# A change to a kernel

A Trainium2 kernel in raw Bass. Each change is traced through the code before it is run; then its result is given, and at the end why.

## The inputs

The reference program's inputs, by name, type and shape:

~~~text
x: float32 [2, 1024, 256]
ctx_1024: float32 [2, 64, 256]
g_xattn: float32 [1]
g_ffn: float32 [1]
L0_xattn_Wq: float32 [256, 16, 64]
L0_xattn_bq: float32 [16, 64]
L0_xattn_Wk: float32 [256, 16, 64]
L0_xattn_bk: float32 [16, 64]
L0_xattn_Wv: float32 [256, 16, 64]
L0_xattn_bv: float32 [16, 64]
L0_xattn_Wo: float32 [16, 64, 256]
L0_xattn_bo: float32 [256]
L0_ffn_W_gate_router: float32 [256, 8]
L0_ffn_expert_bias: float32 [8]
L0_ffn_Wg: float32 [8, 256, 192]
L0_ffn_Wu: float32 [8, 256, 192]
L0_ffn_Wd: float32 [8, 192, 256]
L0_ffn_Wg_s: float32 [256, 192]
L0_ffn_Wu_s: float32 [256, 192]
L0_ffn_Wd_s: float32 [192, 256]
~~~

## The kernel

This version passes the check below. Parts that the changes do not touch are left out, as marked.

~~~python
from contextlib import ExitStack
import concourse.bass as bass
from concourse import mybir
F32 = mybir.dt.float32
F32R = mybir.dt.float32r
I32 = mybir.dt.int32
U32 = mybir.dt.uint32
ALU = mybir.AluOpType
ACT = mybir.ActivationFunctionType
AX_X = mybir.AxisListType.X
P = 128
B, SEQ, D = 2, 1024, 256
# ... lines 13 to 17 left out
E, F = 8, 192
# ... lines 19 to 22 left out
T = TOKENS // P
TB = SEQ // P
TOPK = 2
SLOT_TILES = (TOKENS * TOPK + E * (P - 1)) // P
Q = SLOT_TILES + 1
RING = 4
TURNS = 2
# ... lines 30 to 37 left out
PLANE = 4
# ... lines 39 to 44 left out
def flamingo_layer(nc, x, ctx_kv, g_xattn, g_ffn, Wq, bq, Wk, bk, Wv, bv, Wo, bo,
                   W_router, expert_bias, Wg, Wu, Wd, Wg_s, Wu_s, Wd_s, out):
    stack = ExitStack()
    with stack:
        def sb(name, shape, dt=F32):
            return stack.enter_context(nc.sbuf_tensor(name, shape, dt))
# ... lines 51 to 57 left out
        plane = [AB_free[:, k, 1, :].rearrange("p (t d) -> p t d", d=D) for k in range(TOPK)]
# ... lines 59 to 99 left out
        xn2 = sb("xn2", [P, KEEP, ROW])
        xn2T_hi = [sb(f"xn2T_hi{q}", [P, KC, P], F32R) for q in range(2)]
        xn2T_lo = [sb(f"xn2T_lo{q}", [P, KC, P], F32R) for q in range(2)]
        tanh_g = sb("tanh_g", [P, F])
        gate_act = sb("gate_act", [P, F])
        hid = sb("hid", [P, 2 * P])
        late_hid = sb("late_hid", [P, T, F])
        hT_hi, hT_lo = pT_lo[:, 0:2, :], pT_lo[:, 2, :]
        iota_e = sb("iota_e", [P, E])
        iota_q = sb("iota_q", [P, Q])
        base_tiles = sb("base_tiles", [P, E])
        upper_f = late_hid[:, 0, 0:P]
        upper = sb("upper", [P, P], F32R)
        ones_r = sb("ones_r", [P, P], F32R)
        before = sb("before", [P, E, E])
        expert_b = sb("expert_b", [P, E])
        exp_neg = sb("exp_neg", [P, T, E])
        choice = sb("choice", [P, 4, E])
        top = sb("top", [P, 4, E])
        top_e = sb("top_e", [P, 4, E], U32)
        pair_row = sb("pair_row", [P, T])
        hot = sb("hot", [P, T, TOPK, E])
        hot_val = sb("hot_val", [P, T, TOPK, E])
        mask = sb("mask", [P, T, E], F32R)
        carry = sb("carry", [P, E], F32R)
        slot_i = sb("slot_i", [P, T, TOPK], I32)
        score = sb("score", [P, T, E])
        picked = sb("picked", [P, T, TOPK])
        weight = sb("weight", [P, T, TOPK])
        den = sb("den", [P, T])
        count_i = sb("count_i", [P, E], I32)
        start_prod = sb("start_prod", [P, E, E])
        start_f = sb("start_f", [P, E])
        gap = sb("gap", [P, E])
        tile_e = sb("tile_e", [P, Q])
        tile_gap = sb("tile_gap", [1, Q, E])
        tile_off = sb("tile_off", [1, Q])
# ... lines 137 to 143 stand in the diff
        sct_idx = [sb(f"sct_idx{k}", [P, 1], I32) for k in range(2 * RING)]
        y_sb = [probs[:, k * D:(k + 1) * D] for k in range(RING)]
        xg = [probs[:, RING * D + k * ROW:RING * D + (k + 1) * ROW] for k in range(RING - 1)]
        xg.append(pT_hi[:, :, :].rearrange("p c s -> p (c s)")[:, 0:ROW].bitcast(F32))
        fold = ExitStack()
        def fb(name, shape, dt=F32):
            return fold.enter_context(nc.sbuf_tensor(name, shape, dt))
        Wk_sb = fb("Wk_sb", [P, KC, H * DH])
        Wq_sb = fb("Wq_sb", [P, KC, H * DH])
        Wv_sb = fb("Wv_sb", [P, KC, H * DH])
        Wo_sb = fb("Wo_sb", [P, HP, D])
        WqT = fb("WqT", [P, HP, D])
        ctx_sb = fb("ctx_sb", [P, D])
        ctxT = fb("ctxT", [P, KC, P])
        bias_rows = fb("bias_rows", [3 * HP, P])
        bias_cols = fb("bias_cols", [P, 3 * HP])
        vT = fb("vT", [P, HP, B, P])
        raw_sh = fb("raw_sh", [P, KC, 2 * F + E])
        raw_ds = fb("raw_ds", [FH, 2, D])
        fold.close()
        W_hi = sb("W_hi", [P, E * KC, 2 * F], F32R)
        W_lo = sb("W_lo", [P, E * KC, 2 * F], F32R)
        raw_buf = [sb(f"raw_buf{q}", [P, 4 * D]) for q in range(2)]
        raw_w = [r[:, 0:KC * 2 * F].rearrange("p (k f) -> p k f", k=KC) for r in raw_buf]
        raw_d = [r[:, :].rearrange("p (e k d) -> p e k d", k=2, d=D) for r in raw_buf]
        Wd_hi, Wd_lo = [AB[:, 0, :, :].rearrange("p x (c d) -> p (x c) d", d=D) for AB in (AB_hi, AB_lo)]
        CHUNKS = T // 2
        bank = [stack.enter_context(nc.psum_tensor(f"bank{i}", [P, 512], F32)) for i in range(2, 8)]
        scores_ps = stack.enter_context(nc.psum_tensor("scores_ps", [P, HK], F32))
        pT_ps = bank[0:2]
        att_ps, xT_ps, h_ps, hy_ps = bank[2], bank[3], bank[4], bank[5]
        route = bank[5]
# ... lines 176 to 182 stand in the diff
        late_ps = [[att_ps, scores_ps[:, 0:512], scores_ps[:, 512:1024]][z % 3] if z < NB else sum_ps[z - NB] for z in range(T)]
        diag = [late_hid[:, n, 0:P] for n in range(2 * (T - NB))]
        gT_ps = [bank[3], bank[2]]
        eh_ps = [bank[4], scores_ps[:, 0:512]]
        ehT_ps = [bank[5], scores_ps[:, 512:1024]]
        ey_ps = [bank[0], bank[1]]
        rows_dram = nc.dram_tensor("rows_dram", [(PAD_TILE + 1) * P, ROW], F32, kind="Internal").ap()
        routed_dram = nc.dram_tensor("routed_dram", [TOPK * TOKENS, D], F32, kind="Internal").ap()
        ld_ctx = sem("ld_ctx")
        ld_k = [sem(f"ld_k{g}") for g in range(2)]
        ld_q = [sem(f"ld_q{g}") for g in range(2)]
        ld_x = [sem(f"ld_x{n}") for n in range(3)]
        ld_v = sem("ld_v")
        v_done = sem("v_done")
        ld_o = sem("ld_o")
        ld_misc = sem("ld_misc")
        zeroed = sem("zeroed")
        ld_sh = sem("ld_sh")
        ld_d = [sem("ld_d0"), sem("ld_d1")]
        pool_held = sem("pool_held")
        const_route = sem("const_route")
        route_step = sem("route_step")
        upper_done = sem("upper_done")
        mask_done = sem("mask_done")
        payload_done = sem("payload_done")
        rank_ps_done = sem("rank_ps_done")
        slot_done = sem("slot_done")
        carry_done = sem("carry_done")
        count_ps_done = sem("count_ps_done")
        pad_ready = sem("pad_ready")
        rows_put = [sem(f"rows_put{r}") for r in range(KEEP)]
        pads_put = sem("pads_put")
        filled = [sem(f"filled{s}") for s in range(REGION - FIRST + 1)]
        tile_row_done = sem("tile_row_done")
        tile_src_done = sem("tile_src_done")
        wd_hi_done = sem("wd_hi_done")
        wd_lo_done = sem("wd_lo_done")
# ... lines 220 to 234 left out
        plane0_loaded = [sem(f"plane0_loaded{c}") for c in range(T // PLANE)]
        plane1_loaded = [sem(f"plane1_loaded{c}") for c in range(T // PLANE)]
# ... lines 237 to 240 left out
        chunk_turns_done = sem("chunk_turns_done")
# ... lines 242 to 308 left out
        def token_loop(step, between=lambda t: None, first=1):
            for t in range(first, T):
                between(t)
                step(t, t % 2)
        def expert_loop(eng, step):
            turns = (SLOT_TILES - 5 - 2 * RING) // (TURNS * RING)
            for j in range(-4, 2 * RING):
                step(j, j % (TURNS * RING), None)
            with eng.Fori(0, turns) as i:
                for k in range(TURNS * RING):
                    step(TURNS * RING * (i + 1) + k, k, i)
            for j in range(TURNS * RING * (turns + 1), SLOT_TILES + 2):
# ... lines 321 to 327 left out
        def in_tiles(j):
            return not isinstance(j, int) or 0 <= j < SLOT_TILES
# ... lines 330 to 333 left out
        def after(eng, s, n):
            if not isinstance(n, int) or n > 0:
# ... lines 336 to 340 left out
        def load_plane(eng, k, t, n, loaded):
            rows = routed_dram[t * TOPK * P:(t + n) * TOPK * P, :].rearrange("(t p k) d -> p t k d", p=P, k=TOPK)
            eng.dma_start(plane[k][:, t:t + n, :], rows[:, :, k, :]).then_inc(loaded, 16)
        def fill_first(eng):
            eng.wait_ge(pad_ready, 3)
            eng.dma_start(rows_dram[PAD_TILE * P:(PAD_TILE + 1) * P, :], pad_rows[:, :]).then_inc(pads_put, 16)
            for e in range(E):
                area = rows_dram[e * REGION * P:(e * REGION + FIRST) * P, :]
                eng.dma_start(area.rearrange("(p r) d -> p r d", r=FIRST),
                              pad_rows[:, :].unsqueeze(1).to_broadcast([P, FIRST, ROW])).then_inc(filled[0], 16)
        def fill_next(eng, s):
            areas = rows_dram[0:PAD_TILE * P, :].rearrange("(e s p) d -> s p e d", s=REGION, p=P)
            eng.dma_start(areas[FIRST - 1 + s], pad_rows[:, :].unsqueeze(1).to_broadcast([P, E, ROW])).then_inc(filled[s], 16)
        block = stack.enter_context(nc.Block())
        @block.sync
        def _(sp):
# ... lines 357 to 361 left out
            for j, b_in in enumerate((bq, bk, bv)):
# ... lines 363 to 380 left out
            fill_first(sp)
            sp.wait_ge(B_done, HP)
            sp.wait_ge(wsh_done, 1)
            sp.wait_ge(wsh_hi_done, 2)
            for e in range(E):
                q = e % 2
                after(sp, w_lo_done, e - 1)
                for half, W in enumerate((Wg, Wu)):
                    sp.dma_start(raw_w[q][:, :, half * F:(half + 1) * F],
                                 W[e:e + 1, :, :].rearrange("o (k p) f -> p (o k) f", p=P)).then_inc(raw_loaded[q], 16)
            for n in range(4):
                if n < 2:
                    sp.wait_ge(w_lo_done, E - 1 + n)
                else:
                    sp.wait_ge(wd_lo_done, 2 * (n - 1))
                sp.dma_start(raw_d[n % 2][:, :, 0, :], Wd[2 * n:2 * n + 2, 0:FA, :].rearrange("e p d -> p e d")).then_inc(ld_d[n % 2], 16)
                for p in range(2):
                    sp.dma_start(raw_d[n % 2][p * FB:(p + 1) * FB, :, 1, :],
                                 Wd[2 * n:2 * n + 2, FA:F, :].rearrange("e p d -> p e d")).then_inc(ld_d[n % 2], 16)
                if n == 1:
                    for s in range(1, REGION - FIRST + 1):
                        fill_next(sp, s)
            src_regs = [sp.alloc_register(f"src{r}") for r in range(RING)]
            sources = []
            turns = []
            def turn_values(row):
                return [sp.value_load(row[:, r:r + 1], min_val=16, max_val=16 * (SLOT_TILES // RING + 1))
                        for r in range(RING)]
            sp.wait_ge(tile_src_done, 1)
            for r in range(KEEP):
                sp.wait_ge(rows_put[r], 16 * TOPK * T // KEEP)
            sp.wait_ge(pads_put, 16)
            def expert_step(j, k, i):
                n = j + RING
                if k % RING == 0 and in_tiles(n):
                    sp.load(src_regs, tile_src[0:1, bass.ds(n, RING)])
                    sources[:] = [sp.snap(r, min_val=0, max_val=PAD_TILE * P) for r in src_regs]
# ... lines 418 to 432 stand in the diff
                        sp.wait_ge(late_added, NB)
                    load_plane(sp, k, c * PLANE, PLANE, (plane1_loaded if k else plane0_loaded)[c])
            for c in range(4, NB // 2):
                sp.wait_ge(plane1_added, 2 * (c + 1))
                store(sp, c)
            for r in range(RING):
                sp.wait_ge(scattered[r], 16 * len(range(r, SLOT_TILES, RING)))
            sp.wait_ge(out_stored, 16 * (T // 2))
        @block.gpsimd
        def _(pool):
            nc.gpsimd.memset(ident[:, :], 0.0).then_inc(const_step, 1)
            nc.gpsimd.memset(minus_half[:, :], -0.5).then_inc(const_step, 1)
            nc.gpsimd.memset(eps_col[:, :], LN_EPS).then_inc(const_step, 1)
            nc.gpsimd.memset(minus_one[:, :], -1.0).then_inc(const_step, 1)
            nc.gpsimd.memset(half_row[:, :], 0.5).then_inc(const_half, 1)
            pool.wait_ge(const_step, 4)
            nc.gpsimd.affine_select(out=ident[:, :], in_=ident[:, :], compare_op=ALU.not_equal, fill=1.0,
                                    base=0, pattern=[[-1, P]], channel_multiplier=1).then_inc(const_step, 1)
            for c in range(2):
                nc.gpsimd.memset(prob[c][:, :], 0.0).then_inc(zeroed, 1)
            pool.wait_ge(const_step, 5)
            pool.wait_ge(zeroed, 2)
            nc.gpsimd.memset(vT[:, :, :, :], 0.0).then_inc(zeroed, 1)
            nc.gpsimd.iota(iota_e[:, :], [[1, E]], base=0, channel_multiplier=0,
                           allow_small_or_imprecise_dtypes=True).then_inc(const_route, 1)
            nc.gpsimd.iota(base_tiles[:, :], [[REGION, E]], base=0, channel_multiplier=0,
                           allow_small_or_imprecise_dtypes=True).then_inc(const_route, 1)
            nc.gpsimd.iota(iota_q[:, :], [[1, Q]], base=0, channel_multiplier=0,
                           allow_small_or_imprecise_dtypes=True).then_inc(const_route, 1)
            nc.gpsimd.memset(xn2[:, :, D:ROW], 0.0).then_inc(pad_ready, 1)
            nc.gpsimd.memset(pad_rows[:, :], 0.0).then_inc(pad_ready, 1)
            pool.wait_ge(pad_ready, 2)
            nc.gpsimd.iota(pair_row[:, :], [[TOPK * P, T]], base=0, channel_multiplier=TOPK,
                           allow_small_or_imprecise_dtypes=True).then_inc(const_route, 1)
            nc.gpsimd.memset(pad_rows[:, D + TOPK:D + TOPK + 1], FAR).then_inc(pad_ready, 1)
            nc.gpsimd.iota(before[:, :, :], [[-1, E], [1, E]], base=0, channel_multiplier=0,
# ... lines 469 to 472 left out
            nc.gpsimd.memset(ones_r[:, :].bitcast(F32), 1.0).then_inc(const_route, 1)
            nc.gpsimd.memset(upper_f, 1.0).then_inc(const_route, 1)
            pool.wait_ge(const_route, 9)
            nc.gpsimd.affine_select(out=upper_f, in_=upper_f, compare_op=ALU.is_gt, fill=0.0,
                                    base=0, pattern=[[1, P]], channel_multiplier=-1).then_inc(const_route, 1)
            def norm_factors(b):
                ts = slice(*NORMS[b])
                pool.wait_ge(mv1_done, NORMS[b][1])
                nc.gpsimd.tensor_scalar(ve1[:, ts], mv1[:, ts, 1], LN_EPS, None, ALU.add).then_inc(ln1_step, 1)
# ... lines 482 to 484 left out
                nc.gpsimd.tensor_tensor(shift1[:, ts], mv1[:, ts, 0], rstd1[:, ts], ALU.mult).then_inc(ln1_step, 1)
                pool.wait_ge(ln1_step, 4 * b + 3)
                nc.gpsimd.tensor_scalar(shift1[:, ts], shift1[:, ts], -1.0, 1.0, ALU.mult, ALU.add).then_inc(ln1_step, 1)
# ... lines 488 to 498 left out
            def hidden(v):
# ... lines 500 to 502 left out
                nc.gpsimd.tensor_tensor(gate_act[:, :], tanh_g[:, :], late_hid[:, v, :], ALU.mult).then_inc(gact_done, 1)
                pool.wait_ge(gact_done, v + 1)
                nc.gpsimd.tensor_tensor(late_hid[:, v, :], gate_act[:, :], late_hid[:, v + 1, :], ALU.mult).then_inc(hid_done, 1)
# ... lines 506 to 514 left out
            def put_tile(t, pair=range(TOPK)):
# ... lines 516 to 519 left out
            def second_norm(w):
                pool.wait_ge(mv2_done, w + 1)
                after(pool, xn2_done, w)
                nc.gpsimd.tensor_tensor(ve2[:, :], mv2[:, 1:2], eps_col[:, :], ALU.add).then_inc(ln2_step, 1)
                nc.gpsimd.tensor_tensor(neg_mean2[:, :], mv2[:, 0:1], minus_one[:, :], ALU.mult).then_inc(ln2_step, 1)
# ... lines 525 to 527 left out
                nc.gpsimd.tensor_tensor(shift2[:, :], neg_mean2[:, :], rstd2[:, :], ALU.mult).then_inc(ln2_step, 1)
            def step(t, q):
# ... lines 530 to 539 left out
                if inside(m):
                    pool.wait_ge(inv_done, m + 1)
                    pr = prob[1 - q][:, :].rearrange("p (h k) -> p h k", k=KV)
                    nc.gpsimd.tensor_tensor(pr, pr, row_inv[:, :].unsqueeze(2).to_broadcast([P, H, KV]),
                                            ALU.mult).then_inc(norm_done, 1)
# ... lines 545 to 565 left out
            token_loop(step, between, first=-3)
# ... lines 567 to 569 left out
            def late_add(z):
                pool.wait_ge(late_read, z + 1)
                nc.gpsimd.tensor_tensor(x_sb[:, z, :], late_out[:, z, :], x_sb[:, z, :], ALU.add).then_inc(late_added, 1)
            def expert_step(j, k, i):
                s = j - 2
                ks = (k - 2) % RING
                if in_tiles(s):
                    pool.wait_ge(ycopy_done, s + 1)
                    pool.sem_inc(pool_held, 1)
                    nc.gpsimd.indirect_dma_start(routed_dram[:, :], bass.IndirectOffsetOnAxis(ap=sct_idx[(k - 2) % (2 * RING)][:, 0:1], axis=0),
                                                 y_sb[ks][:, :], None, bounds_check=TOPK * TOKENS - 1,
                                                 oob_is_err=False).then_inc(scattered[ks], 16)
                if isinstance(j, int):
# ... lines 583 to 586 left out
        def _(act):
            def norm_x(n):
                for b, (a, _) in enumerate(NORMS):
# ... lines 590 to 624 left out
            def high_x(u):
                act.wait_ge(xT_done, u + 1)
                after(act, scores_done, u - 1)
                nc.scalar.activation(xnT_hi[u % 2][:, :, :], xT_ps[:, 0:D].rearrange("p (k s) -> p k s", k=KC),
# ... lines 629 to 661 left out
            def second_norm(w):
                act.wait_ge(ln2_step, 4 * w + 4)
                after(act, rows_put[w % KEEP], 16 * TOPK * (w // KEEP))
                nc.scalar.activation(xn2[:, w % KEEP, D + TOPK:D + TOPK + 1], pair_row[:, w:w + 1], ACT.Copy)
# ... lines 666 to 688 left out
            def high_xn2(w, q):
                act.wait_ge(x2T_done, w + 1)
                after(act, h_done, w - 1)
                nc.scalar.activation(xn2T_hi[q][:, :, :], xT_ps[:, 0:D].rearrange("p (k s) -> p k s", k=KC),
# ... lines 693 to 740 left out
            def expert_step(j, k, i):
# ... lines 742 to 748 left out
                if isinstance(j, int) and j == -1:
# ... lines 750 to 755 left out
                if isinstance(j, int) and j == SLOT_TILES:
                    late_hidden(NB)
                    late_hidden(NB + 1)
                if isinstance(j, int) and j == SLOT_TILES + 1:
# ... lines 760 to 769 left out
                n = j - (SLOT_TILES - 2 * (T - NB) + 1) if isinstance(j, int) else -1
# ... lines 771 to 787 left out
        def _(dve):
            dve.wait_ge(ctxT_ps, 1)
            nc.vector.tensor_copy(ctxT[:, :, :], bank[0][:, 0:KC * P].rearrange("p (k s) -> p k s", k=KC)).then_inc(ctxT_done, 1)
            nc.vector.tensor_scalar(bias_cols[:, 0:HP], bank[0][:, 256:256 + HP], DH ** -0.5 / D, None, ALU.mult).then_inc(ctxT_done, 1)
            nc.vector.tensor_copy(bias_cols[:, HP:3 * HP], bank[0][:, 256 + HP:256 + 3 * HP]).then_inc(ctxT_done, 1)
            dve.wait_ge(ctxT_done, 3)
            for j in range(HP // 2):
                dve.wait_ge(wqT_ps, j + 1)
                nc.vector.tensor_reduce(q_sum[:, 2 * j:2 * j + 2], bank[j][:, :].rearrange("p (c d) -> p c d", c=2),
                                        AX_X, ALU.add).then_inc(q_sum_done, 1)
                dve.wait_ge(q_sum_done, j + 1)
                nc.vector.scalar_tensor_tensor(out=q_beta[:, 2 * j:2 * j + 2], in0=q_sum[:, 2 * j:2 * j + 2],
                                               scalar=-DH ** -0.5 / D, in1=bias_cols[:, 2 * j:2 * j + 2],
                                               op0=ALU.mult, op1=ALU.add).then_inc(q_beta_done, 1)
            dve.wait_ge(zeroed, 2)
            for g in range(NG):
                dve.wait_ge(kv_ps, g + 1)
                for p in range(2):
                    rows = slice(64 * p, 64 * p + 64)
                    nc.vector.tensor_tensor(kT[g][rows, :, p, :], bank[4 + g][rows, :].rearrange("q (c s) -> q c s", c=GC),
                                            bias_cols[rows, HP + g * GC:HP + (g + 1) * GC].unsqueeze(2).to_broadcast([64, GC, P]),
                                            ALU.add).then_inc(kv_done, 1)
# ... lines 810 to 823 left out
            def finish_v(g):
# ... lines 825 to 827 left out
                for p in range(2):
                    rows = slice(64 * p, 64 * p + 64)
                    nc.vector.tensor_tensor(vT[rows, pairs, :, 64 * p:64 * p + 64],
                                            bank[4 + g][rows, :].rearrange("q (c b k) -> q c b k", b=B, k=KV),
                                            bias_cols[rows, 2 * HP + g * GC:2 * HP + (g + 1) * GC].unsqueeze(2).unsqueeze(3)
                                            .to_broadcast([64, GC, B, KV]), ALU.add).then_inc(kv_done, 1)
            def B_low(pairs):
                dve.wait_ge(gates_done, 2)
                for c in pairs:
                    dve.wait_ge(B_hi_done, c + 1)
                    nc.vector.scalar_tensor_tensor(out=B_lo[:, :, c, :],
                                                   in0=B_BANKS[c][:, :].rearrange("p (b d) -> p b d", b=B),
                                                   scalar=tgate[:, 0:1], in1=B_hi[:, :, c, :].bitcast(F32),
                                                   op0=ALU.mult, op1=ALU.subtract).then_inc(B_done, 1)
            dve.wait_ge(const_step, 5)
            steps = [0]
            def chain(ins):
                steps[0] += 1
                ins.then_inc(route_step, 1)
                dve.wait_ge(route_step, steps[0])
            def choose(b):
# ... lines 849 to 851 left out
                first = e_at[:, 0:g * TOPK].rearrange("p (t k) -> p t k", k=TOPK)
                dve.wait_ge(logit_done, z)
                chain(nc.vector.tensor_scalar(part, exp_neg[:, a:z, :], 1.0, None, ALU.add))
                chain(nc.vector.reciprocal(part, part))
                chain(nc.vector.tensor_tensor(choice[:, 0:g, :], part,
                                              expert_b[:, :].unsqueeze(1).to_broadcast([P, g, E]), ALU.add))
                for t in range(g):
                    largest = nc.vector.max(top[:, t, :], choice[:, t, :])
                chain(largest)
                for t in range(g):
                    index = nc.vector.max_index(top_e[:, t, :], top[:, t, :], choice[:, t, :])
                chain(index)
                nc.vector.tensor_tensor(first[:, :, 0], top_e[:, 0:g, 0], top_e[:, 0:g, 1], ALU.min)
                chain(nc.vector.tensor_tensor(first[:, :, 1], top_e[:, 0:g, 0], top_e[:, 0:g, 1], ALU.max))
                chain(nc.vector.tensor_tensor(hot[:, a:z, :, :], iota_e[:, :].unsqueeze(1).unsqueeze(1).to_broadcast([P, g, TOPK, E]),
                                              first.unsqueeze(3).to_broadcast([P, g, TOPK, E]), ALU.is_equal))
                r = a % KEEP
                n = min(g, KEEP - r)
                after(dve, rows_put[(z - 1) % KEEP], 16 * TOPK * ((z - 1) // KEEP))
                put = nc.vector.tensor_copy(xn2[:, r:r + n, D:D + TOPK], first[:, 0:n, :])
                if n < g:
                    put = nc.vector.tensor_copy(xn2[:, 0:g - n, D:D + TOPK], first[:, n:g, :])
                put.then_inc(payload_done, 1)
                with nc.allow_low_precision(reason="sums of zeros and ones"):
                    nc.vector.tensor_reduce(mask[:, a:z, :], hot[:, a:z, :, :].rearrange("p t k e -> p t e k"),
                                            AX_X, ALU.add).then_inc(mask_done, 1)
            def place(b, last=False):
                a, z = BATCHES[b]
                g = z - a
                rank = rank_at[:, 0:g * E].rearrange("p (t e) -> p t e", e=E)
                dve.wait_ge(rank_ps_done, b + 1)
                chain(nc.vector.tensor_tensor(hot_val[:, a:z, :, :], hot[:, a:z, :, :],
                                              rank.unsqueeze(2).to_broadcast([P, g, TOPK, E]), ALU.mult))
                with nc.allow_low_precision(reason="row numbers, whole and under 2 ** 15"):
                    nc.vector.tensor_reduce(slot_i[:, a:z, :], hot_val[:, a:z, :, :], AX_X, ALU.add).then_inc(slot_done, 1)
                if last:
                    return
                dve.wait_ge(mask_done, b + 1)
                chain(nc.vector.tensor_reduce(part_ps, mask[:, a:z, :].bitcast(F32).rearrange("p t e -> p e t"), AX_X, ALU.add))
                nc.vector.tensor_tensor(carry[:, :], part_ps, carry[:, :].bitcast(F32), ALU.add).then_inc(carry_done, 1)
                dve.wait_ge(carry_done, b + 2)
            def tables():
                chain(nc.vector.tensor_scalar(count_i[:, :], count_ps, float(P - 1), None, ALU.add))
                chain(nc.vector.tensor_scalar(count_i[:, :], count_i[:, :], P.bit_length() - 1, None, ALU.logical_shift_right))
                chain(nc.vector.tensor_copy(ctiles_ps, count_i[:, :]))
                chain(nc.vector.tensor_tensor(tiles_ps, ctiles_ps, base_tiles[:, :], ALU.subtract))
                chain(nc.vector.tensor_tensor(start_prod[:, :, :], before[:, :, :],
                                              tiles_ps.unsqueeze(1).to_broadcast([P, E, E]), ALU.mult))
                chain(nc.vector.tensor_reduce(start_f[:, :], start_prod[:, :, :], AX_X, ALU.add))
                chain(nc.vector.tensor_tensor(end_ps, tiles_ps, start_f[:, :], ALU.add))
                nc.vector.tensor_scalar(gap[:, :], tiles_ps, -1.0, float(REGION), ALU.mult, ALU.add)
                chain(nc.vector.tensor_tensor(cmp_ps, iota_q[:, :].unsqueeze(2).to_broadcast([P, Q, E]),
                                              end_ps.unsqueeze(1).to_broadcast([P, Q, E]), ALU.is_ge))
                chain(nc.vector.tensor_tensor(tile_gap[:, :, :], cmp_ps[0:1, :, :],
                                              gap[0:1, :].unsqueeze(1).to_broadcast([1, Q, E]), ALU.mult))
                chain(nc.vector.tensor_reduce(tile_off[:, :], tile_gap[:, :, :], AX_X, ALU.add))
# ... lines 908 to 920 stand in the diff
                nc.vector.scalar_tensor_tensor(out=gate_act[:, :], in0=tanh_g[:, :], scalar=1.0, in1=h_ps[:, 0:F],
                                               op0=ALU.add, op1=ALU.mult).then_inc(gact_done, 1)
                dve.wait_ge(gact_done, v + 1)
                nc.vector.tensor_tensor(late_hid[:, v, :], gate_act[:, :], h_ps[:, F:2 * F], ALU.mult).then_inc(hid_done, 1)
            def stacked_low(low, high, ps):
                nc.vector.tensor_tensor(low, ps[:, 0:P], high[:, 0, :].bitcast(F32), ALU.subtract)
                return nc.vector.tensor_tensor(high[FB:P, 1, :], ps[FB:P, P:2 * P], high[FB:P, 1, :].bitcast(F32), ALU.subtract)
            def low_xn2(w, q):
                dve.wait_ge(x2T_hi_done, w + 1)
                nc.vector.tensor_tensor(xn2T_lo[q][:, :, :], xT_ps[:, 0:D].rearrange("p (k s) -> p k s", k=KC),
                                        xn2T_hi[q][:, :, :].bitcast(F32), ALU.subtract).then_inc(x2T_lo_done, 1)
            def second_norm(t):
                dve.wait_ge(att_done, t + 1)
                dve.wait_ge(xn_done, t + 1)
                nc.vector.tensor_tensor(x_sb[:, t, :], att_ps[:, 0:D], x_sb[:, t, :], ALU.add).then_inc(x2_done, 1)
                dve.wait_ge(x2_done, t + 1)
                after(dve, mv2_done, t)
                nc.vector.bn_stats(stats2[:, :], x_sb[:, t, :]).then_inc(stats2_done, 1)
                dve.wait_ge(stats2_done, t + 1)
                after(dve, ln2_step, 4 * t)
                nc.vector.bn_aggr(mv2[:, :], stats2[:, :]).then_inc(mv2_done, 1)
            by_head = scores_ps[:, :].rearrange("p (h k) -> p h k", k=KV)
            def low_x(u):
                dve.wait_ge(xT_hi_done, u + 1)
                nc.vector.tensor_tensor(xnT_lo[u % 2][:, :, :], xT_ps[:, 0:D].rearrange("p (k s) -> p k s", k=KC),
                                        xnT_hi[u % 2][:, :, :].bitcast(F32), ALU.subtract).then_inc(xT_lo_done, 1)
            def low_p(t):
                for h in range(2):
                    dve.wait_ge(pT_hi_done, 2 * t + h + 1)
                    nc.vector.tensor_tensor(pT_lo[:, 4 * h:4 * h + 4, :], pT_ps[h][:, :].rearrange("p (c s) -> p c s", c=4),
                                            pT_hi[:, 4 * h:4 * h + 4, :].bitcast(F32), ALU.subtract).then_inc(pT_lo_done, 1)
            def sum_rows(m):
                dve.wait_ge(exp_done, m + 1)
                after(dve, inv_done, m)
                nc.vector.tensor_reduce(row_sum[:, :], prob[m % 2][:, :].rearrange("p (h k) -> p h k", k=KV),
                                        AX_X, ALU.add).then_inc(sum_done, 1)
                dve.wait_ge(sum_done, m + 1)
                after(dve, norm_done, m)
                nc.vector.reciprocal(row_inv[:, :], row_sum[:, :]).then_inc(inv_done, 1)
            def max_rows(u):
                dve.wait_ge(scores_done, u + 1)
                after(dve, sub_done, u)
                nc.vector.tensor_reduce(row_max[:, :], by_head, AX_X, ALU.max).then_inc(max_done, 1)
            def subtract(u):
                dve.wait_ge(max_done, u + 1)
                after(dve, pT_done, 2 * u - 2)
                nc.vector.tensor_tensor(prob[u % 2][:, :].rearrange("p (h k) -> p h k", k=KV), by_head,
                                        row_max[:, :].unsqueeze(2).to_broadcast([P, H, KV]),
                                        ALU.subtract).then_inc(sub_done, 1)
            def step(t, q):
# ... lines 971 to 973 left out
                for b, (_, z) in enumerate(BATCHES[:MOVED]):
# ... lines 975 to 993 left out
                for b, (_, z) in enumerate(BATCHES):
# ... lines 995 to 1004 left out
            chain(nc.vector.tensor_scalar(before[:, :, :], before[:, :, :], 0.0, None, ALU.is_lt))
# ... lines 1006 to 1020 left out
            B_low([2])
            subtract(1)
            B_low([3, 4])
            low_x(2)
            sum_rows(1)
            low_p(0)
            B_low([5, 6, 7])
            max_rows(2)
            subtract(2)
            second_norm(0)
            token_loop(step)
            place(4)
            choose(5)
            low_xn2(T - 1, (T - 1) % 2)
            hidden(T - 2)
            place(5)
            choose(6)
            dve.wait_ge(count_ps_done, 1)
            place(6, last=True)
            tables()
            hidden(T - 1)
            for n in (2, 3):
                part = slice(4 * n, 4 * n + 4)
                dve.wait_ge(wd_hi_done, n + 1)
                nc.vector.tensor_tensor(Wd_lo[:, part, :], raw_d[n % 2][:, :, :, :].rearrange("p e k d -> p (e k) d"),
                                        Wd_hi[:, part, :].bitcast(F32), ALU.subtract).then_inc(wd_lo_late, 1)
            def scores_again():
                chain(nc.vector.tensor_scalar(score[:, :, :], exp_neg[:, :, :], 1.0, None, ALU.add))
                chain(nc.vector.reciprocal(score[:, :, :], score[:, :, :]))
            def pick():
                chain(nc.vector.tensor_tensor(hot_val[:, :, :, :], hot[:, :, :, :],
                                              score[:, :, :].unsqueeze(2).to_broadcast([P, T, TOPK, E]), ALU.mult))
                chain(nc.vector.tensor_reduce(picked[:, :, :], hot_val[:, :, :, :], AX_X, ALU.add))
            def weigh():
                chain(nc.vector.tensor_tensor(den[:, :], picked[:, :, 0], picked[:, :, 1], ALU.add))
                chain(nc.vector.tensor_scalar(den[:, :], den[:, :], ROUTE_EPS, None, ALU.add))
                chain(nc.vector.reciprocal(den[:, :], den[:, :]))
# ... lines 1058 to 1068 stand in the diff
                                        ALU.logical_shift_left).then_inc(chunk_turns_done, 1)
            def add_low(c):
                dve.wait_ge(plane0_loaded[c], 16)
                for t in range(c * PLANE, (c + 1) * PLANE):
                    nc.vector.scalar_tensor_tensor(out=x_sb[:, t, :], in0=plane[0][:, t, :], scalar=weight[:, t, 0:1],
                                                   in1=x_sb[:, t, :], op0=ALU.mult, op1=ALU.add).then_inc(plane0_added, 1)
            def expert_step(j, k, i):
                n, d = j + 1, j - 1
                kn, kx = (k + 1) % RING, (k + 1) % 2
                ki = (k + 1) % (2 * RING)
                if isinstance(j, int) and j == 4:
                    scores_again()
                if isinstance(j, int) and j == 5:
# ... lines 1082 to 1089 stand in the diff
                                            xnT_hi[kx][:, :, :].bitcast(F32), ALU.subtract).then_inc(gT_lo_done, 1)
                if in_tiles(j):
                    dve.wait_ge(esilu_done, j + 1)
                    after(dve, ehT_done, j)
                    nc.vector.tensor_tensor(hid[:, 0:F], gate_act[:, :], eh_ps[k % 2][:, F:2 * F], ALU.mult)
                    nc.vector.tensor_tensor(hid[:, F:2 * P], gate_act[:, FA:F], eh_ps[k % 2][:, F + FA:2 * F], ALU.mult).then_inc(ehid_done, 1)
                if in_tiles(n):
                    after(dve, scattered[kn], 16 * ring_turn(j, k, i, 1 - RING))
                    nc.vector.scalar_tensor_tensor(out=sct_idx[ki][:, :], in0=xg[kn][:, D:D + 1], scalar=tile_e[:, bass.ds(n, 1)],
                                                   in1=xg[kn][:, D + TOPK:D + TOPK + 1], op0=ALU.not_equal,
                                                   op1=ALU.add).then_inc(sct_idx_done, 1)
                if isinstance(j, int) and j == SLOT_TILES:
                    dve.wait_ge(late_added, NB)
                    dve.wait_ge(weights_done, 1)
                    add_low(0)
                if in_tiles(d):
                    dve.wait_ge(ehT_hi_done, d + 1)
                    stacked_low(hT_lo, hT_hi, ehT_ps[kx]).then_inc(ehT_lo_done, 1)
            expert_loop(dve, expert_step)
            for c in range(NB // PLANE):
                if c:
                    add_low(c)
                dve.wait_ge(plane1_loaded[c], 16)
                for t in range(c * PLANE, (c + 1) * PLANE):
                    dve.wait_ge(plane0_added, t + 1)
                    nc.vector.scalar_tensor_tensor(out=x_sb[:, t, :], in0=plane[1][:, t, :], scalar=weight[:, t, 1:2],
                                                   in1=x_sb[:, t, :], op0=ALU.mult, op1=ALU.add).then_inc(plane1_added, 1)
        @block.tensor
        def _(pe):
            pe.wait_ge(const_step, 5)
            pe.wait_ge(ld_ctx, 16 * 4)
            for k in range(KC):
                nc.tensor.transpose(bank[0][:, k * P:(k + 1) * P], ctx_sb[:, k * P:(k + 1) * P], ident[:, :])
            nc.tensor.transpose(bank[0][:, 256:256 + 3 * HP], bias_rows[:, :], ident[0:3 * HP, 0:3 * HP]).then_inc(ctxT_ps, 1)
            pe.wait_ge(ctxT_done, 3)
            def project(W_sb, loaded):
                for g in range(NG):
# ... lines 1127 to 1176 left out
            def split_product(out_ap, a_hi, a_lo, b_hi, b_lo, first, last):
                nc.tensor.matmul(out_ap, a_hi, b_hi, start=first, stop=False)
# ... lines 1179 to 1214 left out
            def count(tiles, done):
                mm = nc.tensor.matmul(count_ps, ones_r[:, :], carry[:, :], start=True, stop=False)
                for t in tiles:
                    mm = nc.tensor.matmul(count_ps, ones_r[:, :], mask[:, t, :], start=False, stop=t == tiles[-1])
                mm.then_inc(done, 1)
            def rank(b):
# ... lines 1221 to 1224 left out
                nc.tensor.matmul(rank_at[:, 0:g * E], upper[:, :], mask[:, a:z, :].rearrange("p t e -> p (t e)"),
                                 start=True, stop=False, skip_group_check=True)
                for n in range(1, g):
                    nc.tensor.matmul(rank_at[:, n * E:g * E], ones_r[:, :], mask[:, a:z - n, :].rearrange("p t e -> p (t e)"),
                                     start=False, stop=False, skip_group_check=True)
                nc.tensor.matmul(rank_at[:, 0:g * E], ones_r[:, :], carry[:, :].unsqueeze(1).to_broadcast([P, g, E]),
                                 start=False, stop=True, skip_group_check=True).then_inc(rank_ps_done, 1)
            def transpose_xn2(w):
                pe.wait_ge(xn2_done, w + 1)
                pe.wait_ge(xT_lo_done, min(w + 4, T))
                for k in range(KC):
                    mm = nc.tensor.transpose(xT_ps[:, k * P:(k + 1) * P], xn2[:, w % KEEP, k * P:(k + 1) * P], ident[:, :])
# ... lines 1237 to 1249 left out
            def transpose_x(u):
# ... lines 1251 to 1253 left out
                for k in range(KC):
                    mm = nc.tensor.transpose(xT_ps[:, k * P:(k + 1) * P], xn[u % 2][:, k * P:(k + 1) * P], ident[:, :])
# ... lines 1256 to 1275 left out
            def step(t, q):
# ... lines 1277 to 1284 left out
                for b, (_, z) in enumerate(BATCHES):
                    if z + 2 == t and b != 3:
                        rank(b)
                if inside(w) and t < T - 2:
                    transpose_xn2(w)
                if inside(t):
                    attention(t)
                if t == T - 3:
                    rank(3)
                if t >= T - 2:
                    transpose_xn2(w)
            pe.wait_ge(A_done, 4)
            transpose_x(0)
            pe.wait_ge(A_done, 6)
            project(Wv_sb, [(ld_v, 16)] * NG)
            pe.wait_ge(A_done, KC * FOLD_JOBS)
            scores(0)
            transpose_x(1)
            fold_v([0, 1])
            scores(1)
            transpose_x(2)
            fold_v([2, 3, 4, 5])
            pe.wait_ge(B_done, 2)
            transpose_p(0)
            fold_v([6, 7])
            scores(2)
            attention(0)
            token_loop(step, between)
            rank(4)
            shared_up(T - 2, T % 2)
            pe.wait_ge(pT_lo_done, 2 * T)
            late_transpose(0)
            late_transpose(1)
            transpose_xn2(T - 1)
            pe.wait_ge(x2_done, T)
            late_down(0)
            rank(5)
            shared_up(T - 1, (T - 1) % 2)
            late_transpose(2)
            late_down(1)
# ... lines 1325 to 1331 stand in the diff
                late_down(z - 1)
            late_down(NB - 1)
            pe.wait_ge(tile_row_done, 1)
            pe.wait_ge(w_lo_done, E)
            pe.wait_ge(hid_done, T)
            row_regs = [[pe.alloc_register(f"row{q}_{r}") for r in range(RING)] for q in range(TURNS)]
            def expert_step(j, k, i):
                n, y, d = j + 1, j - 2, j - 1
                kn, kr = (k + 1) % RING, k % RING
                if in_tiles(y):
                    y_row = pe.snap(row_regs[(k - 2) // RING % TURNS][(k - 2) % RING], min_val=0, max_val=KC * (E - 1))
                if in_tiles(j):
                    h_row = pe.snap(row_regs[k // RING % TURNS][kr], min_val=0, max_val=KC * (E - 1))
                if isinstance(j, int) and 0 <= j <= 2:
                    pe.wait_ge(late_read, NB - 2 + j)
                if isinstance(j, int) and j == 1:
                    pe.wait_ge(wd_lo_done, 4)
                    pe.wait_ge(wd_lo_late, 2)
                if in_tiles(n):
                    after(pe, gathered[kn], 16 * (ring_turn(j, k, i, 1) + 1))
                    after(pe, gT_lo_done, n - 1)
                    for c in range(KC):
                        mm = nc.tensor.transpose(gT_ps[(k + 1) % 2][:, c * P:(c + 1) * P], xg[kn][:, c * P:(c + 1) * P], ident[:, :])
                    mm.then_inc(gT_done, 1)
                if in_tiles(j):
                    pe.wait_ge(gT_lo_done, j + 1)
                    after(pe, ehid_done, j - 1)
                    for c in range(KC):
                        mm = split_product(eh_ps[k % 2][:, 0:2 * F], xnT_hi[k % 2][:, c, :], xnT_lo[k % 2][:, c, :],
                                           W_hi[:, bass.ds(h_row + c, 1), :], W_lo[:, bass.ds(h_row + c, 1), :],
                                           c == 0, c == KC - 1)
                    mm.then_inc(eh_done, 1)
                if kr == RING - 1 and in_tiles(n):
                    q = (k + 1) // RING % TURNS
                    pe.load(row_regs[q], tile_row[0:1, bass.ds(n, RING)])
                if isinstance(j, int) and j == SLOT_TILES:
                    late_transpose(NB)
                    late_transpose(NB + 1)
                if isinstance(j, int) and j == SLOT_TILES + 1:
# ... lines 1371 to 1392 left out
            for z in range(NB, T):
                pe.wait_ge(plane0_loaded[z // PLANE], 16)
                tail_sum(z, diag[2 * (z - NB)], plane[0][:, z, :])
            for z in range(NB, T):
                pe.wait_ge(plane1_loaded[z // PLANE], 16)
# ... lines 1398 to 1401 left out
def kernel(**inputs):
# ... lines 1403 to 1408 left out
    for name in _INS:
        a = _np.ascontiguousarray(inputs[name])
        arrays[f"in_{name}_dram"] = a
        args.append(nc.dram_tensor(f"in_{name}_dram", a.shape, _mybir.dt.from_np(a.dtype), kind="ExternalInput").ap())
    args.append(nc.dram_tensor("out_dram", (B, SEQ, D), F32, kind="ExternalOutput").ap())
# ... lines 1414 to 1416 left out
~~~

## The check

Each version is built for the chip and then run in the instruction-level simulator with its race detector on. The run must end, and the outputs must be finite and agree with the reference within bounds. A version can fail by a data race, a semaphore race, a deadlock, NaN or inf, wrong values, a read of memory that it has not written, or a refusal by the build. The simulator fills memory that was never written with NaN and refuses most reads of bytes that still belong to an earlier tile.

## Change 1, to the kernel above

~~~diff
--- before.py
+++ after.py
@@ -137,7 +137,8 @@
         tile_src = sb("tile_src", [1, Q], I32)
         tile_row = sb("tile_row", [1, Q + RING], I32)
         ring_ahead = sb("ring_ahead", [1, RING])
-        chunk_count = sb("chunk_count", [1, TOPK, T // PLANE], I32)
+        chunk_sum, chunk_turn, chunk_has = [tile_gap[:, a:z, :] for a, z in ((0, 5), (8, 12), (16, 20))]
+        chunk_count = tile_gap[:, 24:28, :].bitcast(I32)
         chunk_slots = sb("chunk_slots", [1, TOPK, T // PLANE])
         chunk_turns = sb("chunk_turns", [1, TOPK, T // PLANE, RING], I32)
         pad_rows = sb("pad_rows", [P, ROW])
@@ -176,7 +177,7 @@
         rank_at, count_ps = route[:, 0:4 * E], route[:, 32:32 + E]
         score_at, e_at = route[:, 64:64 + 4 * E], route[:, 96:96 + 4 * TOPK]
         part_ps, ctiles_ps, tiles_ps, end_ps = [route[:, c:c + E] for c in (112, 120, 128, 136)]
-        last_ps = route[:, 480:480 + TOPK * T].rearrange("p (k t) -> p k t", t=T)
+        last_ps = xT_ps[:, 256:256 + T * E]
         cmp_ps = route[:, 160:160 + Q * E].rearrange("p (j e) -> p j e", e=E)
         lhT_ps = [pT_ps[z % 2] if z < NB else bank[2 + (z - NB) % 2] for z in range(T)]
         sum_ps = [bank[4], scores_ps[:, 0:512], scores_ps[:, 512:1024], bank[5]]
@@ -418,15 +419,14 @@
                 if in_tiles(n):
                     after(sp, sct_idx_done, j + 1)
                     sp.dma_start(xg[k % RING][:, :], rows_dram[bass.ds(sources[k % RING], P), :]).then_inc(gathered[k % RING], 16)
-                if isinstance(j, int) and 1 <= j < TOPK * T // PLANE:
-                    sp.wait_ge(chunk_turns_done, 1)
-                    turns.append(turn_values(chunk_turns[0:1, (j - 1) // PLANE, (j - 1) % PLANE, :]))
+                for k, first in enumerate((4, 32)):
+                    if isinstance(j, int) and first <= j < first + T // PLANE:
+                        sp.wait_ge(chunk_turns_done, 1)
+                        turns.append(turn_values(chunk_turns[0:1, k, j - first, :]))
             expert_loop(sp, expert_step)
             for k in range(TOPK):
                 for c in range(T // PLANE):
                     n = k * (T // PLANE) + c
-                    if n == 1:
-                        turns.append(turn_values(chunk_turns[0:1, TOPK - 1, T // PLANE - 1, :]))
                     for r in range(RING):
                         sp.wait_ge(scattered[r], turns[n][r])
                     if k:
@@ -908,13 +908,15 @@
                 chain(nc.vector.tensor_tensor(tile_off[:, :], tile_off[:, :], iota_q[0:1, :], ALU.add))
                 nc.vector.tensor_scalar(tile_src[:, :], tile_off[:, :], float(PAD_TILE), float(P), ALU.min,
                                         ALU.mult).then_inc(tile_src_done, 1)
+                nc.vector.memset(chunk_sum[:, 0, :], 0.0)
+                for c in range(T // PLANE):
+                    total = nc.vector.tensor_reduce(chunk_sum[:, c + 1, :],
+                                                    last_ps[0:1, 0:(c + 1) * PLANE * E].rearrange("o (t e) -> o e t", e=E), AX_X, ALU.add)
+                chain(total)
                 chain(nc.vector.tensor_reduce(tile_e[:, :], cmp_ps, AX_X, ALU.add))
                 chain(nc.vector.tensor_scalar(tile_e[:, :], tile_e[:, :], float(E - 1), None, ALU.min))
                 nc.vector.tensor_scalar(tile_row[:, 0:Q], tile_e[0:1, :], float(KC), None,
                                         ALU.mult).then_inc(tile_row_done, 1)
-                for c in range(T // PLANE):
-                    total = nc.vector.tensor_reduce(chunk_slots[:, :, c], last_ps[0:1, :, 0:(c + 1) * PLANE], AX_X, ALU.add)
-                chain(total)
             def hidden(v):
                 after(dve, hid_done, v)
                 dve.wait_ge(tanh_done, v + 1)
@@ -1058,11 +1060,15 @@
                 chain(nc.vector.tensor_scalar(den[:, :], den[:, :], tgate[:, 1:2], None, ALU.mult))
                 nc.vector.tensor_tensor(weight[:, :, :], picked[:, :, :], den[:, :].unsqueeze(2).to_broadcast([P, T, TOPK]),
                                         ALU.mult).then_inc(weights_done, 1)
-            def count_chunks():
-                chain(nc.vector.tensor_scalar(chunk_count[:, :, :], chunk_slots[:, :, :], float(P - 1), None, ALU.add))
-                chain(nc.vector.tensor_scalar(chunk_count[:, :, :], chunk_count[:, :, :], P.bit_length() - 1, None, ALU.logical_shift_right))
-                chain(nc.vector.tensor_tensor(chunk_slots[:, :, :], chunk_count[:, :, :],
-                                              start_f[0:1, E - TOPK:E].unsqueeze(2).to_broadcast([1, TOPK, T // PLANE]), ALU.add))
+            def last_turns():
+                chain(nc.vector.tensor_scalar(chunk_count, chunk_sum[:, 1:5, :], float(P - 1), None, ALU.add))
+                chain(nc.vector.tensor_scalar(chunk_count, chunk_count, P.bit_length() - 1, None, ALU.logical_shift_right))
+                chain(nc.vector.tensor_tensor(chunk_turn, chunk_count, start_f[0:1, :].unsqueeze(1).to_broadcast([1, T // PLANE, E]), ALU.add))
+                nc.vector.tensor_tensor(chunk_has, chunk_sum[:, 1:5, :], chunk_sum[:, 0:4, :], ALU.is_gt)
+            def count_turns():
+                chain(nc.vector.tensor_tensor(chunk_turn, chunk_turn, chunk_has, ALU.mult))
+                nc.vector.tensor_reduce(chunk_slots[:, 0, :], chunk_turn[:, :, 0:E - 1], AX_X, ALU.max)
+                chain(nc.vector.tensor_reduce(chunk_slots[:, 1, :], chunk_turn, AX_X, ALU.max))
                 chain(nc.vector.tensor_tensor(chunk_turns[:, :, :, :], chunk_slots[:, :, :].unsqueeze(3).to_broadcast([1, TOPK, T // PLANE, RING]),
                                               ring_ahead[:, :].unsqueeze(1).unsqueeze(1).to_broadcast([1, TOPK, T // PLANE, RING]), ALU.add))
                 nc.vector.tensor_scalar(chunk_turns[:, :, :, :], chunk_turns[:, :, :, :], RING.bit_length() - 1, 4, ALU.logical_shift_right,
@@ -1082,8 +1088,10 @@
                     pick()
                 if isinstance(j, int) and j == 6:
                     weigh()
-                if isinstance(j, int) and j == -2:
-                    count_chunks()
+                if isinstance(j, int) and j == 1:
+                    last_turns()
+                if isinstance(j, int) and j == 2:
+                    count_turns()
                 if in_tiles(n):
                     dve.wait_ge(gT_hi_done, n + 1)
                     nc.vector.tensor_tensor(xnT_lo[kx][:, :, :], gT_ps[kx][:, 0:D].rearrange("p (k s) -> p k s", k=KC),
@@ -1325,7 +1333,7 @@
             late_transpose(3)
             late_down(2)
             rank(6)
-            nc.tensor.matmul(last_ps, ones_r[:, :], mask[:, :, E - TOPK:E].rearrange("p t k -> p k t"), start=True, stop=True)
+            nc.tensor.matmul(last_ps, ones_r[:, :], mask[:, :, :].rearrange("p t e -> p (t e)"), start=True, stop=True)
             count(range(*BATCHES[6]), count_ps_done)
             for z in range(4, NB):
                 late_transpose(z)
~~~

### Trace

1. Hunks in order.
 - `chunk_sum`, `chunk_turn`, `chunk_has`, `chunk_count` become views of `tile_gap`, rows 0:5, 8:12, 16:20, 24:28 (the last as I32).
 - `last_ps` moves from `route` (bank[5]) to `xT_ps[:, 256:256 + T*E]` (bank[3]).
 - SP loads turn values at j = 4..7 and 32..35 instead of 1..7 plus one after the loop.
 - `tables()` gains a memset and four reductions into `chunk_sum`, before `tile_row_done`; the old reductions into `chunk_slots` go.
 - `count_chunks` becomes `last_turns` and `count_turns`.
 - Their calls move from j == -2 to j == 1 and j == 2.
 - The PE matmul counts all experts of all tiles.

2. Shapes. T = 2048/128 = 16, SLOT_TILES = (4096 + 1016)//128 = 39, Q = 40. `tile_gap` is [1, 40, 8], so row 28 is inside it and the four views are disjoint. Bitcasting F32 to I32 keeps the size. `last_ps` takes 128 fp32 columns, 256..383 of a 512-column bank. The matmul operands are F32R, with 128 moving columns: legal.

3. Can the new matmul hit bank[3] while ACT or DVE still reads `xT_ps` columns 0:256? PE runs `transpose_xn2(T - 1)`, then `shared_up(T - 1, ...)`, then `rank(6)`, then this matmul. `shared_up` consumes the xn2T_hi/lo pair that ACT and DVE make from that bank; its wait is left out. On the printed lines there is one more tie: DVE runs `low_xn2(T - 1, ...)` before `choose(6)`, and `rank(6)` needs the mask of that batch. `low_xn2` itself waits `x2T_hi_done`. No conflict is shown.

4. Who overwrites bank[3] before DVE reads it? `late_transpose(4..NB-1)` uses `pT_ps`, banks 0 and 1. The first later writer is the gather transpose n = 0 at j = -1, into `gT_ps[0]` = bank[3]. PE passes `pe.wait_ge(tile_row_done, 1)` first, and DVE increments that after `chain(total)`, which now stands ahead of it. Moving the reductions up puts them ahead of that increment, so this wait covers them. The reads themselves follow `count_ps_done`; that matmul is later than the `last_ps` one, and the Trainium skill (TensorE page) states that matmuls complete in program order.

5. `tables()` reuse of `tile_gap`: the `tile_off` reduction that reads it is chained, and the next chain waits too. The memset of row 0 and reductions into rows 1..4 write disjoint bytes. For c = 0 the input is 32 columns seen as [1, 8, 4], output [1, 8]; for c = 3 it is 128 columns, [1, 8, 16]. One operand is in PSUM. `chain(total)` carries the increment on the last of the queue and DVE waits for it, which covers the memset and the first three. Closed.

6. Values. Cumulative count of chunk c plus 127, shifted by 7, plus `start_f` gives the number of slot tiles through the last row of that expert. Experts with no rows in the chunk are zeroed; plane 0 takes the maximum over experts 0..6, since the smaller expert of a pair is at most 6, and plane 1 over all eight. With rows for expert 6 or 7 in a 512-token chunk this equals the earlier bound. The arithmetic holds.

7. SP turns. turns = (39 - 5 - 8)//8 = 3, so the static tail begins at j = 32 and ends at 40. j = 4..7 append four entries for k = 0, and j = 32..35 append four for k = 1: index `k * 4 + c` matches. The inner `for k, first` overwrites the parameter k only after its last use. Does `sp.wait_ge(chunk_turns_done, 1)` at j = 4 deadlock? The SP gather at j = 4 already needs `sct_idx_done` 5, made in DVE's step 3, after `count_turns` in step 2. No cycle.

8. `last_turns` at j = 1. Three operations are chained: `chunk_count`, the shift, `chunk_turn`. The fourth is `nc.vector.tensor_tensor(chunk_has, chunk_sum[:, 1:5, :], chunk_sum[:, 0:4, :], ALU.is_gt)`, with no `then_inc` and no wait after it. `count_turns` opens with `chain(nc.vector.tensor_tensor(chunk_turn, chunk_turn, chunk_has, ALU.mult))`. The wait inside `chain` comes after that instruction, so it does not protect its operands. What orders the write of `chunk_has` with this read?

9. List DVE increments after the write, in step j = 1: `gT_lo_done` to 3 (n = 2), `ehid_done` to 2, `sct_idx_done` to 3, `ehT_lo_done` to 1. Any wait that depends on one of these would cover the write. DVE waits before the top of step 2:
 - `gT_hi_done` >= 3: PE's transpose n = 2 asks only `gT_lo_done` >= 1.
 - `esilu_done` >= 2: PE's product for tile 1 waits `gT_lo_done` >= 2, from DVE step 0, and `after(pe, ehid_done, 0)` asks nothing.
 - `ehT_done` >= 1 and `ehT_hi_done` >= 1: tile 0, whose `ehid_done` 1 came in step 0.
 - `scattered`: ring turn of n = 2 is not positive, no wait.
 None needs an increment issued after `chunk_has`. `gT_lo_done` 3 is first asked for by PE's product of tile 2, whose result DVE awaits in step 2, below `count_turns`. Some ACT waits are left out, but no printed dependency returns in time.

10. Does the queue order suffice? The Trainium skill (VectorE page) says the DRAIN does not make a same-engine read-after-write safe and lists a semaphore as a cure; it also measured one intervening operation as enough, so silicon may well give right data. The kernel, however, orders even distant pairs by semaphore: `dve.wait_ge(weights_done, 1)` for a weight written over thirty steps before, `dve.wait_ge(plane0_added, t + 1)` in the plane 1 loop, `after(dve, sub_done, u)` for a mere reuse. That is what a checker asking for explicit order would require, and this pair has none.

11. Rest of `count_turns`: the product is chained; the `chunk_slots` row 0 reduction has no increment but the row 1 reduction behind it is chained; `chunk_turns` is chained before its shift, and SP reads after `chunk_turns_done`. Closed.

12. Weighing: banks, values, register order and deadlock all close. The single open place is the write of `chunk_has` at j = 1 against its read at j = 2, ordered only by DVE issue order, on every schedule. The forecast is a data race report on that view of `tile_gap`; the doubt is whether the detector accepts the intervening Vector operations as order.

Verdict before the run: it fails with a data race (chance of passing: 35 in 100).

### Result

The version failed with a data race.

~~~text
RaceCondition: Single-core race (core 0)
READ(tile_gap) without proper synchronization with prior op WRITE(tile_gap) which is DVE instruction #405, but this READ is only synchronized with DVE instructions through #404.
Prior Instruction I-3147 : DVE TensorTensor wait:S[route_step]>=80 out=[dt.float32@tile_gap_set+128:[[320, 1], [1, 32]]] in=[dt.float32@tile_gap_set+8:[[320, 1], [1, 32]], dt.float32@tile_gap_set:[[320, 1], [1, 32]]] op=AluOpType.is_gt 
Current Instruction I-3158 : DVE TensorTensor out=[dt.float32@tile_gap_set+64:[[320, 1], [1, 32]]] in=[dt.float32@tile_gap_set+64:[[320, 1], [1, 32]], dt.float32@tile_gap_set+128:[[320, 1], [1, 32]]] op=AluOpType.mult  update:S[route_step]++1
~~~

## Trying a fix

Steps 8 and 9 found this fault. The message's write I-3147, DVE instruction #405, is the `is_gt` into `chunk_has` (`tile_gap_set+128`); its read I-3158 is the `mult` opening `count_turns`, synchronized only through #404. The write itself needs `chain`.

~~~diff
--- before.py
+++ after.py
@@ -1065,5 +1065,5 @@
                 chain(nc.vector.tensor_scalar(chunk_count, chunk_count, P.bit_length() - 1, None, ALU.logical_shift_right))
                 chain(nc.vector.tensor_tensor(chunk_turn, chunk_count, start_f[0:1, :].unsqueeze(1).to_broadcast([1, T // PLANE, E]), ALU.add))
-                nc.vector.tensor_tensor(chunk_has, chunk_sum[:, 1:5, :], chunk_sum[:, 0:4, :], ALU.is_gt)
+                chain(nc.vector.tensor_tensor(chunk_has, chunk_sum[:, 1:5, :], chunk_sum[:, 0:4, :], ALU.is_gt))
             def count_turns():
                 chain(nc.vector.tensor_tensor(chunk_turn, chunk_turn, chunk_has, ALU.mult))
~~~

The write now increments `route_step`, and DVE waits for that count before going on, so the read at j == 2 comes after it. The wait depends only on DVE's own instruction, and `steps` renumbers the later chains, so no deadlock follows. The other unmarked writes, the memset and reductions, are followed by a chained one. What remains is a hidden fault in the bank[3] reuse, the SP registers or the turn values; none shows on the printed lines. Chance of passing: 88 in 100.

The patched version passed the check.

The run confirms that wrapping the `is_gt` ends the reported race and that no other fault showed; the patched version was not run on a chip. It cures the fault, keeps the whole change, and gives up only the room for `chunk_has` to run on into the following Vector work. "The write itself needs `chain`" is too strong: `dve.wait_ge(sct_idx_done, 3)` at the head of `count_turns`, an increment issued later in step 1, would also order it.

## Why change 1 failed

The deciding rule, for two Vector instructions like the message's pair: the read needs a wait that covers the write, or an explicit drain between them, even on one engine. Before the change `chunk_has` did not exist, and each intermediate result of `count_chunks` was chained before its next reader.

On a chip harm is unlikely: the VectorE page measured that one intervening DVE op removes the stale read, and six printed ones stand here (`xnT_lo`, two `hid`, `sct_idx`, two in `stacked_low`). Those measurements cover other instruction forms; not run for this pair.

The trace in hindsight. The forecast before the first run was right. Steps 8 and 9 decided it, and their counts hold.

Step 6 is too wide: "With rows for expert 6 or 7 in a 512-token chunk this equals the earlier bound". Plane 0 needs rows of expert 6 and plane 1 rows of expert 7; with only expert 6 present, plane 1 can take a different bound.

Step 3 rested on the left-out waits of `shared_up` and `rank`, and step 9's `scattered` and ACT points on left-out lines. The message settles step 12's doubt: intervening Vector operations do not count as order. The patched version keeps the other changes, and the check objects to none of them.

To carry over. When a result is left without an increment after the last chained instruction of a helper, and another helper reads it first thing, look for an increment issued at or after the write that the reader's engine awaits before the read; a wrapper that waits only after its own instruction does not protect that instruction's operands.
